# A change to a kernel

A Trainium2 kernel in raw Bass. Each change is traced through the code before it is run; then its result is given, and at the end why.

## The inputs

From the reference program:

~~~python
kernel_name = 'mk_macaron_d4_jaxref_r8_46a4c3'
~~~

The reference program's inputs, by name, type and shape:

~~~text
L0_attn_x: float32 [2, 1024, 128]
L0_attn_log_A: float32 [128]
L0_attn_B_w: float32 [128, 128]
L0_attn_B_b: float32 [128]
L0_attn_C_w: float32 [128, 128]
L0_attn_C_b: float32 [128]
L0_ffn_cn_w1: float32 [128, 128]
L0_ffn_cn_b1: float32 [128]
L0_ffn_cn_w2: float32 [128, 64]
L0_ffn_cn_b2: float32 [64]
L0_ffn_cn_w3: float32 [64, 32]
L0_ffn_cn_b3: float32 [32]
L0_ffn_cn_w4: float32 [32, 1]
L0_ffn_cn_b4: float32 [1]
L0_ffn_gc_w1: float32 [128, 64]
L0_ffn_gc_b1: float32 [64]
L0_ffn_gc_w2: float32 [64, 32]
L0_ffn_gc_b2: float32 [32]
L0_ffn_gc_w3: float32 [32, 1]
L0_ffn_gc_b3: float32 [1]
L0_ffn_adaptive_range: float32 [1]
L1_attn_Wq: float32 [128, 128]
L1_attn_bq: float32 [128]
L1_attn_Wk: float32 [128, 128]
L1_attn_bk: float32 [128]
L1_attn_Wv: float32 [128, 128]
L1_attn_bv: float32 [128]
L1_attn_Wo: float32 [128, 128]
L1_attn_bo: float32 [128]
L1_ffn_router_w: float32 [128, 8]
L1_ffn_up_w: float32 [7, 128, 512]
L1_ffn_gate_w: float32 [7, 128, 512]
L1_ffn_down_w: float32 [7, 512, 128]
L1_ffn_shared_up_w: float32 [128, 512]
L1_ffn_shared_gate_w: float32 [128, 512]
L1_ffn_shared_down_w: float32 [512, 128]
L2_attn_norm_w: float32 [128]
L2_attn_norm_b: float32 [128]
L2_attn_qkv_w: float32 [384, 128]
L2_attn_qkv_b: float32 [384]
L2_attn_proj_w: float32 [128, 128]
L2_attn_proj_b: float32 [128]
L2_ffn_w1_w: float32 [512, 128]
L2_ffn_w1_s: float32 [512]
L2_ffn_w2_w: float32 [512, 128]
L2_ffn_w2_s: float32 [512]
L2_ffn_h1_w: float32 [512, 512]
L2_ffn_h1_s: float32 [512]
L2_ffn_h2_w: float32 [512, 512]
L2_ffn_h2_s: float32 [512]
L2_ffn_w3_w: float32 [128, 512]
L2_ffn_w3_s: float32 [128]
L3_attn_norm1_w: float32 [128]
L3_attn_norm2_w: float32 [128]
L3_attn_g_wq: float32 [128, 128]
L3_attn_g_kv_down: float32 [128, 32]
L3_attn_g_k_up: float32 [32, 32]
L3_attn_g_v_up: float32 [32, 32]
L3_attn_g_wo: float32 [128, 128]
L3_attn_l_wq: float32 [128, 128]
L3_attn_l_wk: float32 [128, 32]
L3_attn_l_wv: float32 [128, 32]
L3_attn_l_wo: float32 [128, 128]
L3_ffn_Wg: float32 [128, 32]
L3_ffn_W1: float32 [32, 128, 64]
L3_ffn_W2: float32 [32, 64, 128]
L3_ffn_W3: float32 [32, 128, 64]
L3_ffn_Ws1: float32 [128, 128]
L3_ffn_Ws2: float32 [128, 128]
L3_ffn_Ws3: float32 [128, 128]
~~~

## The kernel

This version passes the check below. Parts that the changes do not touch are left out, as marked.

~~~python
from contextlib import ExitStack
import numpy as np
import concourse.bass as bass
from concourse import mybir
ALU = mybir.AluOpType
ACT = mybir.ActivationFunctionType
AX = mybir.AxisListType
F32 = mybir.dt.float32
BF16 = mybir.dt.bfloat16
U16 = mybir.dt.uint16
I32 = mybir.dt.int32
P = 128
# ... lines 13 to 16 left out
CH = 512
NC = N // CH
TPC = CH // P
# ... lines 20 to 55 left out
class Core:
    def __init__(self, nc, ctx):
        self.nc, self.ctx = nc, ctx
# ... lines 59 to 66 left out
        self.zero = self.sb(ctx, "zero", [P, 8 * ROW])
# ... lines 68 to 71 left out
        self.psum = ctx.enter_context(nc.psum_tensor("psum", [P, 8, CH], F32))
    def sb(self, ctx, name, shape, dt=F32):
# ... lines 74 to 90 left out
    def constant_products(self, pe, bank, n, at=0, wide=2 * P):
        for _ in range(n):
            pe.matmul(self.psum[:, bank, at:at + wide], self.c("ident"), self.const[:, 0:wide], start=True, stop=True, skip_group_check=True)
# ... lines 94 to 96 left out
class LayerNorm:
    BANKS = (6, 7)
    def __init__(self, core, ctx, tag, banks=BANKS, ahead=0, call=None):
        self.k = core
        self.call = call
        self.banks = banks
# ... lines 103 to 110 left out
        if call is not None:
            self.joined = core.sem(ctx, tag + "joined")
    def join(self, v, c):
        if self.call is None:
# ... lines 115 to 119 left out
    def statistics(self, v, c):
        k = self.k
        tiles = range(TPC * c, TPC * (c + 1))
        if self.call is not None:
# ... lines 124 to 136 left out
    def vector(self, v):
        self.statistics(v, self.ahead)
        for c in range(self.ahead, NC):
            if c + 1 < NC:
                self.statistics(v, c + 1)
            self.normalise(v, c)
# ... lines 143 to 150 left out
    def tensor(self, pe, c):
# ... lines 152 to 154 left out
        for t in range(TPC):
            if c >= self.ahead:
                pe.wait_ge(self.xn_ready, TPC * (c - self.ahead) + t + 1)
            ins = pe.transpose(k.psum[:, self.banks[c % len(self.banks)], t * P:(t + 1) * P], k.xn[:, TPC * c + t, :], k.c("ident"))
        ins.then_inc(self.turned, 1)
    def scalar(self, act, c):
        k = self.k
        act.wait_ge(self.turned, c + 1)
        act.activation(k.xnT[:, c * CH:(c + 1) * CH], k.psum[:, self.banks[c % len(self.banks)], :], ACT.Copy).then_inc(self.xnT_ready, 1)
class Ahead:
    def __init__(self, core, ctx, tag, src, dst, behind=None, rms_eps=None, grow=None, eps=LN_EPS):
# ... lines 166 to 213 left out
class FrontNorm:
    def __init__(self, core, ctx, tag, on_scalar=False, places=PLACES, banks=None, by_vector=()):
        self.k = core
        self.places = places
        self.banks = banks
        self.by_vector = by_vector
        self.minus = core.sb(ctx, tag + "minus", [P, NT]) if on_scalar else None
# ... lines 221 to 224 left out
        self.rstd_ready = core.sem(ctx, tag + "rstd_ready") if on_scalar else self.root_ready
        if on_scalar:
            self.minus_step = core.sem(ctx, tag + "minus_step")
        self.xn_ready = core.sem(ctx, tag + "xn_ready")
        if by_vector:
# ... lines 230 to 234 left out
    def source(self, p, i):
        k = self.k
        if self.banks is None:
            return k.x[:, TPC * self.places[p] + i, :]
        return k.psum[:, self.banks[p], i * P:(i + 1) * P]
    def wait_rows(self, eng, p, n=TPC):
        if p in self.by_vector:
            eng.wait_ge(self.xn_by_vector, TPC * self.by_vector.index(p) + n)
# ... lines 243 to 251 left out
    def pool(self, g, p):
# ... lines 253 to 257 left out
        minus = self.minus is not None and p not in self.by_vector
# ... lines 259 to 266 left out
    def vector(self, v, p, from_x=False):
        k = self.k
        v.wait_ge(self.var_ready, TPC * (p + 1))
        v.wait_ge(self.root_ready, p + 1)
        done = self.xn_by_vector if p in self.by_vector else self.xn_ready
        for i, t in enumerate(self.tiles(p)):
            src = k.x[:, t, :] if from_x else self.source(p, i)
            v.tensor_scalar(k.xn[:, t, :], src, k.meanvar[:, t, 0:1], k.rstd[:, t:t + 1],
                            ALU.subtract, ALU.mult).then_inc(done, 1)
    def scalar(self, act, p):
        k = self.k
        act.wait_ge(self.rstd_ready, p + 1)
        for i, t in enumerate(self.tiles(p)):
            act.activation(k.xn[:, t, :], self.source(p, i), ACT.Identity, bias=self.minus[:, t:t + 1],
                           scale=k.rstd[:, t:t + 1]).then_inc(self.xn_ready, 1)
# ... lines 282 to 287 left out
    def copy(self, act, p, bank, total=None):
        k = self.k
        act.wait_ge(self.turned, p + 1)
        act.activation(k.xnT[:, p * CH:(p + 1) * CH], k.psum[:, bank, :], ACT.Copy, accum_out=total).then_inc(self.xnT_ready, 1)
# ... lines 292 to 304 left out
        a, _ = L0_COLS[name]
# ... lines 306 to 308 left out
def later_loads(core, sp, dram, loads, sorted_x, routed_y, cleared, shared_load):
# ... lines 310 to 314 left out
    for call in range(2):
        for rows in (sorted_x[call], routed_y[call][0:sorted_x[call].shape[0], :]):
            K, W = rows.shape[0] // (8 * P), 8 * rows.shape[1]
            zeros = core.zero[:, 0:W].unsqueeze(1).broadcast_to([P, K, W])
            sp.dma_start(rows.rearrange("(k p r) w -> p k (r w)", p=P, r=8), zeros).then_inc(cleared, 16)
def front_stage(core, w0, w0_in, w0_rest, first, later, tag):
# ... lines 321 to 323 left out
    L2_BANK, L3_BANK, CTX_BANK = 4, 6, 7
    TAIL_BANK = (4, 5, 7, 6)
    SCAN_BANK = (0, 1, 2, 3)
    LAST = (0, 2, 1, 3)
    SUMS = 1.0 / T
    HALF = P // 2
    def w(name, rows=P):
        a, n = L0_COLS[name]
        return w0[0:rows, a:a + n]
    with ExitStack() as ctx:
# ... lines 334 to 340 stand in the diff
        hid2 = core.sb(ctx, tag + "hid2", [P, NC // 2, CH])
        hid3 = core.sb(ctx, tag + "hid3", [64, NC // 2, CH])
        gate = core.sb(ctx, tag + "gate", [P, NC, CH])
        prod = core.sb(ctx, tag + "prod", [P, NC, CH])
        halves = core.sb(ctx, tag + "halves", [P, NC, CH])
        ctx_sum = core.sb(ctx, tag + "ctx_sum", [P, NC])
        g1 = core.sb(ctx, tag + "g1", [64, NB])
        g2 = core.sb(ctx, tag + "g2", [32, NB])
        gth = core.sb(ctx, tag + "gth", [P, NB])
# ... lines 350 to 419 left out
        def _(v):
# ... lines 421 to 426 left out
                s.chain(v.tensor_reduce(behind[:, :], core.c("earlier"), AX.X, ALU.add))
# ... lines 428 to 438 left out
            def decay_row():
                v.wait_ge(decay_ready, 1)
                s.chain(v.tensor_scalar(decay[:, :], decay[:, :], 0.5, 0.5, ALU.mult, ALU.add))
                v.tensor_scalar(decays[:, :], core.zero[:, 0:CH], decay[:, 0:1], None, ALU.add).then_inc(decays_ready, 1)
# ... lines 443 to 508 left out
            v.memset(core.zero[:, :], 0.0).then_inc(core.zero_set, 1)
# ... lines 510 to 524 left out
            joined_statistics(0)
            output(2, 2)
            output(2, 3)
            joined_statistics(1)
            joined_statistics(2)
            joined_statistics(3)
            scan(0)
            scan(1)
            scanned_statistics(0)
# ... lines 534 to 539 stand in the diff
            norms[2].vector(v, 3)
            shifts(1)
            first_cycle(3)
            middle_cycle(4)
            last_cycle(5)
            output(5, 2)
            next_statistics(0)
            product(5, 3)
            output(5, 3)
# ... lines 549 to 552 left out
        def _(pe):
# ... lines 554 to 559 left out
            def layer2(cyc, q):
                for p in (2 * q, 2 * q + 1):
                    pe.wait_ge(hid1_ready, cyc * NC + p + 1)
                    if cyc == CYCLES:
                        pe.wait_ge(kept, TAIL_BANK.index(L2_BANK + q) + 1)
# ... lines 565 to 567 left out
            def layer3(cyc, q):
                a, _ = L0_COLS["cn_w3"]
                pe.wait_ge(hid2_ready, cyc * PAIRS + q + 1)
                if cyc == CYCLES:
                    pe.wait_ge(kept, TAIL_BANK.index(L3_BANK + q) + 1)
                if L3_BANK + q == CTX_BANK:
# ... lines 574 to 582 left out
            def global_layer(call, i):
                name, rows, cols, src = (("gc_w1", 128, 64, ctx_sum), ("gc_w2", 64, 32, g1), ("gc_w3", 32, 128, g2))[i]
                dst = core.psum[0:cols, CTX_BANK, NB * i:NB * (i + 1)]
# ... lines 586 to 590 left out
                if call:
                    pe.wait_ge(kept, TAIL_BANK.index(CTX_BANK) + 1)
# ... lines 593 to 619 left out
            def open_with_x(call, p):
                cyc = CYCLES * (call + 1) - 1
                bank = TAIL_BANK[p]
                if bank < L3_BANK:
                    pe.wait_ge(hid2_ready, cyc * PAIRS + bank - L2_BANK + 1)
                else:
                    pe.wait_ge(hid3_ready, cyc * PAIRS + bank - L3_BANK + 1)
                if call:
                    pe.wait_ge(kept, p + 1)
                pe.matmul(core.psum[:, bank, :], core.c("ident"), x_of(p), start=True, stop=False, skip_group_check=True)
            def add_output(cyc, p):
                pe.wait_ge(out_ready, outs(cyc, p))
                for t in range(TPC):
# ... lines 633 to 638 stand in the diff
            def output_bias(p):
                row = w("C_b", 1).unsqueeze(1).broadcast_to([1, TPC, D])
                norms[1].wait_rows(pe, p)
                pe.matmul(core.psum[:, TAIL_BANK[p], :].rearrange("p (t d) -> p t d", d=D), core.c("ones")[0:1, :], row,
                          start=False, stop=False, skip_group_check=True)
            def output_product(p):
                pe.wait_ge(h_ready, p + 1)
                for t in range(TPC):
                    ins = pe.matmul(core.psum[:, TAIL_BANK[p], t * P:(t + 1) * P], h[:, p, t * P:(t + 1) * P], w("C_wT"),
# ... lines 648 to 660 stand in the diff
            head(0)
            cycle(1)
            layer4(1, 1)
            cycle(2)
            pe.wait_ge(w0_rest, 16)
            pe.wait_ge(core.const_in, 16)
            pe.wait_ge(halved, 1)
            open_with_x(0, 0)
            layer4(2, 1)
            add_output(2, 0)
            open_with_x(0, 1)
            add_output(2, 1)
            open_with_x(0, 2)
            add_output(2, 2)
# ... lines 675 to 694 stand in the diff
            layer1(3, 0)
            layer1(3, 1)
            norms[2].turn(pe, 2, 2)
            norms[2].turn(pe, 3, 3)
            head(3)
            cycle(4)
            layer4(4, 1)
            cycle(5)
# ... lines 703 to 711 left out
            core.constant_products(pe, SCAN_BANK[0], 4)
        @block.scalar
        def _(act):
            def global_net(call, layer):
                act.wait_ge(ctx_pe, 3 * call + layer + 1)
                if layer == 0:
                    ins = act.activation(g1[:, :], core.psum[0:64, CTX_BANK, 0:NB], ACT.Gelu, bias=w("gc_b1", 64), scale=SUMS)
                elif layer == 1:
                    ins = act.activation(g2[:, :], core.psum[0:32, CTX_BANK, NB:2 * NB], ACT.Gelu, bias=w("gc_b2", 32))
                else:
                    act.wait_ge(half_ready, 2)
                    ins = act.activation(gth[:, :], core.psum[:, CTX_BANK, 2 * NB:3 * NB], ACT.Tanh, bias=half_b[:, 1:2], scale=0.5)
# ... lines 724 to 737 left out
            def sums_of(p):
                return ctx_sum[:, p:p + 1]
            def keep(call, p):
                if call == 0:
                    norms[2].wait_rows(act, p)
                else:
                    act.wait_ge(back, NC + LAST.index(p) + 1)
                    if p in NEXT:
                        act.wait_ge(norms[3].var_ready, TPC * (NEXT.index(p) + 1))
                act.activation(x_of(p), core.psum[:, TAIL_BANK[p], :], ACT.Copy).then_inc(kept, 1)
# ... lines 748 to 778 left out
            norms[0].copy(act, 0, 0, sums_of(0))
            norms[0].copy(act, 1, 1, sums_of(1))
            act.wait_ge(w0_in, 16)
            gelu1(0, 0)
            norms[0].copy(act, 2, 2, sums_of(2))
            gelu1(0, 1)
            norms[0].copy(act, 3, 3, sums_of(3))
# ... lines 786 to 791 left out
            norms[1].copy(act, 0, SCAN_BANK[0])
            norms[1].scalar(act, 1)
            input_bias(0)
            norms[1].copy(act, 1, SCAN_BANK[1])
            norms[1].scalar(act, 2)
            input_bias(1)
            norms[1].copy(act, 2, SCAN_BANK[2])
            norms[1].scalar(act, 3)
            input_bias(2)
            norms[1].copy(act, 3, SCAN_BANK[3])
# ... lines 802 to 816 stand in the diff
            cycle(5)
            for p in range(NC):
                keep(1, p)
def top1_stage(core, ahead, w1, w1_in, dram_experts, shared, shared_in, sorted_x, routed_y, cleared, scattered, returned, call, tag, later=False, last_work=None):
    nc = core.nc
    E, HT = 8, 4
    H = HT * P
    GATE_AT, UP_AT, DOWN_AT = 0, H, 2 * H
    BLOCKS = (N + (E - 1) * (P - 1)) // P
# ... lines 826 to 833 left out
    with ExitStack() as ctx:
# ... lines 835 to 923 left out
        def _(act):
# ... lines 925 to 953 left out
            if last_work is not None:
                last_work(act)
        @block.tensor
        def _(pe):
# ... lines 958 to 1065 left out
            core.constant_products(pe, HIDT, 9 if later else 3)
# ... lines 1067 to 1176 left out
def mlp_stage(core, w2, w2_in, tag, ahead, norms, call=None):
# ... lines 1178 to 1193 left out
    with ExitStack() as ctx:
# ... lines 1195 to 1256 left out
        def _(act):
# ... lines 1258 to 1268 left out
            def keep(u, p, which, read_by):
                for j in range(HALF):
                    act.wait_ge(product_pe, multiplied(u, p, j))
                    if u and read_by is not None:
                        act.wait_ge(summed, sum_of(u - 1, read_by, j))
                    dst = kept[:, which, j, :] if which < 2 else result(u, HALF + j, 1)
                    act.activation(dst, core.psum[:, BANK_A + j, :], ACT.Copy).then_inc(kept_ready, 1)
            def gelu(u, row, side, which=None):
                scale = ("sh1", "sh2")[u // 2]
                for j in range(HALF):
                    dst = result(u, HALF * row + j, side)
                    if which is None:
# ... lines 1281 to 1286 left out
            for u in range(UNITS):
                keep(u, P1, 0, C11)
                gelu(u, 0, 0, C11)
                keep(u, P6, 1, C21)
                keep(u, P5, 2, None)
# ... lines 1292 to 1295 left out
        def _(pe):
# ... lines 1297 to 1372 left out
            core.constant_products(pe, BANK_A, 11 if call is not None else 6)
        @block.vector
        def _(v):
# ... lines 1376 to 1379 left out
            if call is not None:
# ... lines 1381 to 1393 left out
            for c in range(NC):
                for j in range(HT):
                    n = c * HT + j
                    if call is not None and n == 1:
                        ln.statistics(v, 2)
                    if call is not None and n == 2:
# ... lines 1400 to 1470 left out
    def __init__(self, core, ctx, tag, src, dst, rms=False, eps=LN_EPS, ahead=0, grow=None):
# ... lines 1472 to 1500 left out
    def vector(self, v):
        self.statistics(v, self.ahead)
        for c in range(self.ahead, NC):
            if c + 1 < NC:
                self.statistics(v, c + 1)
            self.normalise(v, c)
# ... lines 1507 to 1531 left out
    def scalar(self, act, c, gain=1.0, bias=0.0):
        k = self.k
        act.wait_ge(self.turned, c + 1)
        act.activation(k.xnT[:, c * CH:(c + 1) * CH], k.psum[:, self.BANKS[c % 2], :], ACT.Identity, bias=bias, scale=gain).then_inc(self.xnT_ready, 1)
class Stacks:
    PARTS = 3
    GUARDS = slice(96, 96 + PARTS)
    def __init__(self, core, ctx, tag, sems, scratch, rows, key_shape, ring, ahead, pair=1):
# ... lines 1540 to 1548 left out
    def blank(self, sp, zero, blanked):
        unused = slice(self.PARTS ** 2 * HD, P)
        k = self.ks[unused, :, :, :].rearrange("r s h t -> r (s h t)") if len(self.ks.shape) == 4 else self.ks[unused, :, :].rearrange("r s t -> r (s t)")
        for rows in (self.qs[unused, :, :, :, :].rearrange("r s f h t -> r (s f h t)"), k):
            dst = rows.bitcast(F32).rearrange("r (n c) -> r n c", c=CH)
            sp.dma_start(dst, zero[unused, 0:CH].unsqueeze(1).broadcast_to(dst.shape)).then_inc(blanked, 16)
# ... lines 1555 to 1567 left out
        step, odd = divmod(c, self.pair)
# ... lines 1569 to 1597 left out
    def scalar(self, act, p):
        for i, step in enumerate(self.steps):
            source = self.stacks.last[i]
            if p:
                act.wait_ge(self.rest_ready[i], p)
                source = self.rest[i]
            elif step >= 2:
                act.wait_ge(self.spilled[i][step % 2], 16 * (self.stacks.PARTS, self.stacks.pair)[i] * (step // 2))
            act.activation(self.parts[i][:, p, step % 2, :], source, ACT.Copy).then_inc(self.part_ready[i], 1)
    def vector(self, v, p):
        for i, step in enumerate(self.steps):
            v.wait_ge(self.part_ready[i], p)
            if p > 1:
                v.wait_ge(self.rest_ready[i], p - 1)
            v.tensor_tensor(self.rest[i], self.stacks.last[i] if p == 1 else self.rest[i], self.parts[i][:, p - 1, step % 2, :],
                            ALU.subtract).then_inc(self.rest_ready[i], 1)
# ... lines 1614 to 1618 left out
class Split:
# ... lines 1620 to 1652 left out
    def sync_all(self, sp):
        half = NC // NB
        self.stacks.blank(sp, self.k.zero, self.blanked)
# ... lines 1656 to 1662 left out
class BankSplit:
    PARTS = 3
    def __init__(self, core, ctx, tag, banks, stacks):
        self.k, self.banks, self.stacks = core, banks, stacks
# ... lines 1667 to 1675 left out
    def part(self, act, step, p, i):
# ... lines 1677 to 1682 left out
        act.activation(self.parts[i][:, p, step % 2, :], self.banks[i][step % 2], ACT.Copy).then_inc(self.part_ready[i], 1)
    def subtract(self, pe, step, p, i):
        n = self.banks[i][step % 2].shape[0]
        pe.wait_ge(self.part_ready[i], self.PARTS * step + p)
        pe.matmul(self.banks[i][step % 2], self.minus[0:n, 0:n], self.parts[i][:, p - 1, step % 2, :], start=False, stop=True,
# ... lines 1688 to 1690 left out
    def sync_all(self, sp):
        half = NC // NB
        self.stacks.blank(sp, self.k.zero, self.blanked)
# ... lines 1694 to 1714 left out
    def scalar(self, act):
        act.wait_ge(self.w3_in, 16)
        for f, name in enumerate(("cos", "sin")):
            for g in range(GROUP):
                dst = self.wide[:, f, :, g * GROUP * HD:(g + 1) * GROUP * HD].rearrange("p k (d h) -> p k d h", h=GROUP)
                src = self.w(name).rearrange("p (k d) -> p k d", d=HD).unsqueeze(3).broadcast_to([P, self.TILES, HD, GROUP])
                act.activation(dst, src, ACT.Copy).then_inc(self.wide_ready, 1)
def rope_project_stage(core, w3, w3_in, rope, v_all, stacks, tag):
# ... lines 1723 to 1730 left out
    with ExitStack() as ctx:
        ln = LayerNorm(core, ctx, tag, banks=(NORM_BANK, V_BANK, NORM_BANK, NORM_BANK))
# ... lines 1733 to 1757 left out
        def _(pe):
# ... lines 1759 to 1773 left out
            for i in range(2):
                pe.matmul(totals[i], core.zero[0:1, 0:P], core.zero[0:1, 0:CH], start=True, stop=True).then_inc(seeded, 1)
# ... lines 1776 to 1803 left out
            core.constant_products(pe, NORM_BANK, 8)
# ... lines 1805 to 1884 left out
def attend_guarded_stage(core, late_load, masks, masks_in, v_all, stacks, ones, w_out, w_out_in, b_out, out, tag, norms):
# ... lines 1886 to 1893 left out
    LAG = 2
    SLOTS = 3
    MAX_BANK = (3, 4, 5)
    O_BANK = (6, 7)
# ... lines 1898 to 1947 left out
    with ExitStack() as ctx:
# ... lines 1949 to 2062 left out
                        values_in(n + 1)
        @block.tensor
        def _(pe):
            pe.wait_ge(masks_in, 16)
            pe.wait_ge(w_out_in, 16)
            pe.matmul(core.psum[:, O_BANK[1], 0:D], b_out[0], b_out[1], start=True, stop=True).then_inc(bias_pe, 1)
            def bank_of(i):
                if i >= len(MAX_BANK):
                    pe.wait_ge(max_read, i - len(MAX_BANK) + 1)
# ... lines 2072 to 2077 stand in the diff
                last = hi == (qt + 1) * P
                for k, hh in enumerate(range(h0, h0 + heads)):
                    end = k == heads - 1
                    ins = by_quarters(pe, bank[:, k * wide:(k + 1) * wide], qs[0:ROWS, n % RING, qt // KPH, hh, qt % KPH * P:(qt % KPH + 1) * P], ks[0:ROWS, n % RING, hh, lo:hi],
                                      start=k == 0, stop=end and not last)
                    if last:
                        ins = by_quarters(pe, bank[:, (k + 1) * wide - P:(k + 1) * wide], mask("ident"), mask("future_key"), start=False, stop=end)
                ins.then_inc(max_pe, 1)
            def max_turn(i, n, half):
# ... lines 2087 to 2097 left out
            def scores(n, u):
# ... lines 2099 to 2105 left out
                if count >= SLOTS:
                    pe.wait_ge(probs_ready, count - SLOTS + 1)
                bank = core.psum[:, count % SLOTS, :]
# ... lines 2109 to 2170 left out
            core.constant_products(pe, MAX_BANK[0], 3)
            for b in range(BLOCKS - LAG, BLOCKS):
                values(GROUPS - 1, b)
            core.constant_products(pe, MAX_BANK[0], 1)
            turn(GROUPS - 1, 1)
            core.constant_products(pe, MAX_BANK[0], 1)
            pe.wait_ge(o_ready, 2 * GROUPS)
            project_turn(NC - 1, O_BANK[1])
            core.constant_products(pe, MAX_BANK[0], 1)
            project(NC - 1, O_BANK[0])
        @block.scalar
        def _(act):
            def exps(n, u):
# ... lines 2184 to 2189 left out
                src = core.psum[:, count % SLOTS, 0:heads * wide].rearrange("p (h q) -> p h q", q=wide)
# ... lines 2191 to 2284 left out
def attend_causal_stage(core, masks, masks_in, v_all, stacks, w_out, w_out_in, out, tag, norms):
# ... lines 2286 to 2292 left out
    LAG = 2
    SLOTS = 3
    O_BANK = (6, 7)
# ... lines 2296 to 2312 left out
    with ExitStack() as ctx:
# ... lines 2314 to 2319 left out
        keep = core.sb(ctx, tag + "keep", [P, P])
# ... lines 2321 to 2371 left out
        def _(pe):
            pe.wait_ge(w_out_in, 16)
            def scores(n, u):
# ... lines 2375 to 2379 left out
                if count >= SLOTS:
                    pe.wait_ge(probs_ready, count - SLOTS + 1)
                for hh in range(h0, h0 + heads):
                    bank, off = place(hh, heads, wide, count % SLOTS)
                    end = hh == h0 + heads - 1 or place(hh + 1, heads, wide, count % SLOTS)[0] != bank
# ... lines 2385 to 2440 left out
                        c, half = PROJECT[n, b - 1]
                        project(c, O_BANK[half])
            for b in range(BLOCKS - LAG, BLOCKS):
                values(GROUPS - 1, b)
            core.constant_products(pe, 0, 1)
            turn(GROUPS - 1, 1)
            core.constant_products(pe, 0, 1)
            pe.wait_ge(o_ready, 2 * GROUPS)
# ... lines 2449 to 2455 stand in the diff
                b, h0, heads = units[u]
                half, kt, at, wide, diagonal = blocks[b]
                count = n * UNITS + u
                if u == first_unit[b] and n * BLOCKS + b >= PROBS:
                    act.wait_ge(pv_pe, n * BLOCKS + b - PROBS + 1)
                act.wait_ge(score_pe, count + 1)
                at_bank = 2 * (count % SLOTS)
                if heads == 2:
# ... lines 2464 to 2484 left out
        def _(v):
# ... lines 2486 to 2490 left out
            def mask_probs(n, b):
                v.wait_ge(probs_ready, n * UNITS + first_unit[b + 1])
                part = probs[:, (n * BLOCKS + b) % PROBS, :, 0:P]
                v.tensor_tensor(part, part, keep[:, :].unsqueeze(1).broadcast_to([P, G, P]), ALU.mult).then_inc(masked, 1)
# ... lines 2495 to 2505 left out
            v.tensor_scalar(keep[:, :], mask("past_query"), -1.0, None, ALU.is_ge).then_inc(keep_ready, 1)
# ... lines 2507 to 2541 left out
def attend_band_stage(core, masks, masks_in, v_all, stacks, window, w_out, w_out_in, out, also, tag):
# ... lines 2543 to 2550 left out
    REACH = SUB + window
# ... lines 2552 to 2556 left out
    LAG = 2
    SLOTS = 2
    TURN_BANK, Y_BANK, O_BANK = 4, 5, 6
    PROJECT = {GPB * UNITS + 1: 0, GPB * UNITS + 4: 1}
    with ExitStack() as ctx:
# ... lines 2562 to 2567 left out
        keep = core.sb(ctx, tag + "keep", [P, REACH])
# ... lines 2569 to 2613 left out
        def _(pe):
            def scores(step):
# ... lines 2616 to 2618 left out
                if step >= SLOTS:
                    pe.wait_ge(probs_ready, step - SLOTS + 1)
                for i in range(PER_UNIT):
                    for j in range(4):
# ... lines 2623 to 2625 left out
                        dst = core.psum[rows, step % SLOTS * PER_UNIT + i, 0:WIDE].rearrange("p (h q) -> p h q", q=REACH)
# ... lines 2627 to 2662 left out
                for t in range(TPC):
                    ins = pe.transpose(core.psum[:, bank, t * P:(t + 1) * P], otok[:, TPC * c + t, :], core.c("ident"))
                ins.then_inc(oT_pe, 1)
            def project(c, bank):
                pe.wait_ge(oT_ready, c + 1)
                for t in range(TPC):
                    ins = pe.matmul(core.psum[:, bank, t * P:(t + 1) * P], core.xnT[:, c * CH + t * P:c * CH + (t + 1) * P], w_out, start=True, stop=True)
                ins.then_inc(y_pe, 1)
# ... lines 2671 to 2676 stand in the diff
                    values(step - LAG)
                if u == 0 and n:
                    turn(n - 1, 0)
                if u == 2 and n:
                    turn(n - 1, 1)
                if step in PROJECT:
                    c = PROJECT[step]
                    pe.wait_ge(o_ready, 2 * GPB - 1 + c)
                    project_turn(c, TURN_BANK)
# ... lines 2686 to 2696 left out
            project_turn(NC - 2, TURN_BANK)
# ... lines 2698 to 2704 left out
        def _(act):
# ... lines 2706 to 2714 left out
            for step in range(STEPS):
# ... lines 2716 to 2719 left out
                src = core.psum[:, step % SLOTS * PER_UNIT:(step % SLOTS + 1) * PER_UNIT, 0:WIDE]
# ... lines 2721 to 2727 left out
                if step - 1 in PROJECT:
                    copy_turned(PROJECT[step - 1], TURN_BANK)
            copy_o(GROUPS - 1, 1)
            copy_turned(NC - 2, TURN_BANK)
            copy_turned(NC - 1, 0)
        @block.vector
        def _(v):
# ... lines 2735 to 2752 left out
            for j in range(SUBS):
                rows = slice(SUB * j, SUB * (j + 1))
                v.tensor_scalar(keep[rows, :], masks[rows, a + SUB * j:a + SUB * j + REACH], -1.0, None, ALU.is_ge).then_inc(keep_ready, 1)
# ... lines 2756 to 2758 left out
            for step in range(STEPS):
# ... lines 2760 to 2762 left out
                v.tensor_tensor(part, part, keep[:, :].unsqueeze(1).broadcast_to([P, PER_UNIT * G, REACH]), ALU.mult).then_inc(masked, 1)
# ... lines 2764 to 2776 left out
def channels_stage(core, w4, w4_in, xr, tag, norms):
# ... lines 2778 to 2780 left out
    S_BANK, M_BANK = (4, 5), (6, 7)
# ... lines 2782 to 2784 left out
    with ExitStack() as ctx:
# ... lines 2786 to 2821 left out
            for norm in following:
                norm.pool(g, 0)
        @block.tensor
        def _(pe):
            pe.wait_ge(w4_in, 16)
            def score(t):
                pe.wait_ge(qk_ready, t + 1)
                ins = pe.matmul(core.psum[:, S_BANK[t // KT], 0:D], qk[:, t, 0, :], qk[:, t, 1, :], start=t % KT == 0, stop=t % KT == KT - 1)
                if t % KT == KT - 1:
# ... lines 2831 to 2836 stand in the diff
                if c >= 2:
                    pe.wait_ge(v_ready, c - 1)
                pe.matmul(core.psum[:, 2 + c % 2, :], w("vT"), core.xnT[:, c * CH:(c + 1) * CH], start=True, stop=True).then_inc(v_pe, 1)
                for t in range(TPC * c, TPC * (c + 1)):
                    if t >= 2:
                        pe.wait_ge(qk_ready, t - 1)
                    dst = core.psum[:, t % 2, 0:2 * D]
                    pe.matmul(dst, core.xnT[:, t * P:(t + 1) * P], w("qkT"), start=True, stop=True).then_inc(qk_pe, 1)
                    if t:
# ... lines 2846 to 2860 left out
            core.constant_products(pe, S_BANK[0], 3)
        @block.scalar
        def _(act):
# ... lines 2864 to 2868 left out
            for b in range(NB):
                act.wait_ge(most_ready, b + 1)
                act.activation(prob[:, b, :], core.psum[:, S_BANK[b], 0:D], ACT.Exp, bias=most[:, b:b + 1], scale=SCALE,
# ... lines 2872 to 2876 left out
        def _(v):
# ... lines 2878 to 2889 left out
            for b in range(NB):
                v.wait_ge(score_pe, b + 1)
                s.chain(v.tensor_reduce(most[:, b:b + 1], core.psum[:, S_BANK[b], 0:D], AX.X, ALU.max))
# ... lines 2893 to 2908 left out
def top4_stage(core, ahead, w5, w5_in, dram_experts, dram_factor, tag, norm=None, last_work=None, dram_out=None):
# ... lines 2910 to 2915 left out
    LAG = EARLY - NC
# ... lines 2917 to 2920 left out
    SLOTS, FACTORS, PRODS, HIDS = 6, 3, LAG + 2, 4
    LOGITS, RANKS, TOTALS, TURNED = 3, 3, 2, 2
    def g_bank(n):
        return 4 + 2 * (n % 2)
# ... lines 2925 to 2933 left out
    with ExitStack() as ctx:
        ln = LayerNorm(core, ctx, tag, banks=(0, 1), ahead=ahead)
# ... lines 2936 to 2947 left out
        before = core.sb(ctx, tag + "before", [P, P])
# ... lines 2949 to 2951 left out
        slot = core.sb(ctx, tag + "slot", [P, SLOTS, 3, P])
# ... lines 2953 to 2970 left out
        slot_in = [core.sem(ctx, f"{tag}slot_in{s}") for s in range(SLOTS)]
# ... lines 2972 to 2982 left out
        if dram_out is not None:
            stored = core.sem(ctx, tag + "stored")
        if last_work is not None:
# ... lines 2986 to 3010 left out
        def _(sp):
            def weights(pair):
                if pair >= SLOTS:
                    sp.wait_ge(down_pe, (pair - SLOTS + 2) * NC)
                sp.dma_start(slot[:, pair % SLOTS, :, :], dram_experts[pair]).then_inc(slot_in[pair % SLOTS], 16)
# ... lines 3016 to 3022 left out
            for pair in range(SLOTS):
# ... lines 3024 to 3031 left out
            for pair in range(PAIRS):
                if pair + FACTORS < PAIRS:
                    factors(pair + FACTORS)
                if pair + SLOTS < PAIRS:
                    weights(pair + SLOTS)
            if dram_out is not None:
                out = dram_out.rearrange("(t p) d -> p t d", p=P)
# ... lines 3039 to 3043 left out
        def _(act):
            def evacuate(n):
# ... lines 3046 to 3048 left out
                act.activation(silu[:, n % 2, :], core.psum[:, g_bank(n), :], ACT.Silu).then_inc(silu_ready, 1)
# ... lines 3050 to 3066 left out
            if last_work is not None:
                last_work(act, wide_made)
        @block.tensor
        def _(pe):
# ... lines 3071 to 3090 left out
            def up(n):
                c, pair = chunk_of(n), pair_of(n)
                sl = shared[:, :, :] if pair < 0 else slot[:, pair % SLOTS, :, :]
                if n == 0:
                    pe.wait_ge(shared_in, 16)
                elif c == 0:
                    pe.wait_ge(slot_in[pair % SLOTS], 16 * (pair // SLOTS + 1))
# ... lines 3098 to 3100 left out
                pe.matmul(core.psum[:, g_bank(n), :], sl[:, 0, :], xc, start=True, stop=True).then_inc(gate_pe, 1)
# ... lines 3102 to 3106 left out
            def down(n):
                c, pair = chunk_of(n), pair_of(n)
                if pair < 0:
                    pe.wait_ge(early_ready, n + 1)
                    left, weights = prod[:, n % PRODS, :], shared[:, 2, :]
                else:
                    pe.wait_ge(hid_ready, n - NC + 1)
                    left, weights = hid[:, n % HIDS, :], slot[:, pair % SLOTS, 2, :]
                for t in range(TPC):
                    ins = pe.matmul(core.psum[:, c, t * P:(t + 1) * P], left[:, t * P:(t + 1) * P], weights,
                                    start=pair < 0 and t == 0, stop=False, skip_group_check=True)
                ins.then_inc(down_pe, 1)
# ... lines 3119 to 3124 stand in the diff
            ln.tensor(pe, 2)
            logits(1)
            up(1)
            ln.tensor(pe, 3)
            logits(2)
            up(2)
            logits(3)
            for n in (3, 4, 5):
                up(n)
# ... lines 3134 to 3155 left out
            if dram_out is None:
                core.constant_products(pe, g_bank(0), 3)
# ... lines 3158 to 3160 left out
            v.tensor_tensor(before[:, :], core.c("earlier"), core.c("ones"), ALU.subtract).then_inc(before_set, 1)
# ... lines 3162 to 3241 left out
class TurnTable:
# ... lines 3243 to 3245 left out
    def __init__(self, core, ctx, tag, w5, kind):
        self.src = w5[:, L3_COLS[kind + "cos"][0]:L3_COLS[kind + "cos"][0] + 2 * self.TILES * HD]
        self.turn_by = core.sb(ctx, tag + "turn_by", [P, 2, self.TILES, HD * GROUP])
        self.table = core.sb(ctx, tag + "table", [P, self.TILES, 2, self.QK])
    def scalar(self, act, wide_made, nth):
        wide, n = self.turn_by, 2 * self.TILES * HD
        by_tile = self.src.unsqueeze(2).broadcast_to([P, n, GROUP])
        act.activation(wide[:, :, :, :].rearrange("p f k (d h) -> p (f k d) h", h=GROUP), by_tile, ACT.Copy).then_inc(wide_made, 1)
        act.wait_ge(wide_made, nth)
        for f in range(2):
            dst = self.table[:, :, f, :].rearrange("p k (g r) -> p k g r", r=HD * GROUP)
            act.activation(dst, wide[:, f, :, :].unsqueeze(2).broadcast_to([P, self.TILES, self.HN // GROUP, HD * GROUP]), ACT.Copy)
def gqa_project_stage(core, w5, w5_in, table, v_all, stacks, xr, kind, tag):
# ... lines 3259 to 3267 left out
    with ExitStack() as ctx:
        if kind == "g":
# ... lines 3270 to 3279 left out
        sp_ = BankSplit(core, ctx, tag, [[core.psum[0:n, bank, :] for bank in banks] for n, banks in ((D, (4, 6)), (PAIR * VW, (5, 7)))], stacks)
        stacks.last = [sp_.banks[0][(NC - 1) % 2], sp_.banks[1][(NC // PAIR - 1) % 2]]
        both = core.sb(ctx, tag + "both", [P, TPC, 2, QK])
# ... lines 3283 to 3297 left out
        if kind == "g":
# ... lines 3299 to 3308 left out
        QKV_BANK, Q_BANK, K_BANK = (0, 1, 2, 3), (4, 6), (5, 7)
# ... lines 3310 to 3312 left out
        def _(g):
            sp_.pool(g)
            ln.pool(g)
            if kind == "g":
# ... lines 3317 to 3324 left out
            sp_.sync_all(sp)
        @block.tensor
        def _(pe):
            pe.wait_ge(w5_in, 16)
            if kind == "g":
                pe.transpose(core.psum[0:LATENT, DOWN_BANK, 0:P], w("g_down"), core.c("ident")).then_inc(down_pe, 1)
                ln.tensor(pe, 0)
                pe.wait_ge(down_ready, 1)
                a = L3_COLS["g_k"][0]
# ... lines 3334 to 3339 stand in the diff
                pe.matmul(core.psum[:, QKV_BANK[t % TPC], 0:WIDE], core.xnT[:, t * P:(t + 1) * P], weights, start=True, stop=True).then_inc(qkv_pe, 1)
            def project(c):
                for t in range(TPC * c, TPC * (c + 1)):
                    project_tile(t)
            def turn(c):
                pe.wait_ge(heads_ready, c + 1)
                if c == 0:
                    pe.wait_ge(sp_.minus_ready, 1)
                if c == 1:
# ... lines 3349 to 3367 left out
            if kind == "l":
                ln.tensor(pe, 0)
            ln.tensor(pe, 1)
            if kind == "g":
# ... lines 3372 to 3381 left out
            project_tile(3 * TPC + 2)
            subtract(0, 2)
            project_tile(3 * TPC + 3)
            turn(1)
            for c in range(1, NC - 1):
                subtract(c, 1)
                if c == NC - 2:
                    core.constant_products(pe, QKV_BANK[0], 4, CH - P, P)
                subtract(c, 2)
# ... lines 3391 to 3396 stand in the diff
            gain = w("norm1" if kind == "g" else "norm2")
            def values(k):
                t = 2 * k
                act.wait_ge(turned_by, k + 1)
                bank = QKV_BANK[t % TPC]
                act.activation(v_all[:, t:t + 2, :], core.psum[:, bank:bank + 2, 2 * QK:WIDE], ACT.Copy).then_inc(v_ready, 1)
            def part(c, p):
                sp_.part(act, c, p, 0)
                step, odd = divmod(c, PAIR)
# ... lines 3406 to 3419 left out
            if kind == "g":
# ... lines 3421 to 3428 left out
            if kind == "l":
# ... lines 3430 to 3454 left out
            act.activation(early[:, :], core.zero[:, 0:1], ACT.Exp)
        @block.vector
        def _(v):
# ... lines 3458 to 3462 left out
            def products(c, k):
# ... lines 3464 to 3467 left out
                bank = QKV_BANK[2 * k]
# ... lines 3469 to 3517 left out
def build(nc, dram, dram_out):
    with ExitStack() as ctx:
        core = Core(nc, ctx)
# ... lines 3521 to 3534 left out
        scratch = [nc.dram_tensor("scratch_q", (NB, HALVES, GPB * HD, Split.PARTS, GROUP * CH), BF16, kind="Internal").ap(),
                   nc.dram_tensor("scratch_k", (Split.PARTS, NB, P, T), BF16, kind="Internal").ap()]
        scratch3 = [scratch[0], nc.dram_tensor("scratch_k3", (Split.PARTS, NB, 4 * HD, T), BF16, kind="Internal").ap()]
# ... lines 3538 to 3545 left out
        sorted_x = [nc.dram_tensor(f"sorted_x{call}", ((BLOCKS + 2) * P, ROW), F32, kind="Internal").ap() for call in range(2)]
        routed_y = [nc.dram_tensor(f"routed_y{call}", (N + P + BLOCKS * P, D), F32, kind="Internal").ap() for call in range(2)]
        cleared = core.weight_sem(ctx, "cleared")
        core.routed_in = [core.weight_sem(ctx, f"routed_in{c}") for c in range(NC)]
        core.x_in = [core.weight_sem(ctx, f"x_in{c}") for c in range(NC)]
        core.ident_in = core.weight_sem(ctx, "ident_in")
        core.const_in = core.weight_sem(ctx, "const_in")
        w0_rest = core.weight_sem(ctx, "w0_rest")
        shared_in = core.weight_sem(ctx, "shared_in")
        core.doubled = core.weight_sem(ctx, "doubled")
        core.zero_set = core.weight_sem(ctx, "zero_set")
        core.mhalf_set = core.weight_sem(ctx, "mhalf_set")
        core.numbered = core.weight_sem(ctx, "numbered")
# ... lines 3559 to 3580 left out
        factors = nc.dram_tensor("factors", (32, N), F32, kind="Internal").ap()
        xr = core.sb(ctx, "gl_xr", [P, NT, D])
        tables = {kind: TurnTable(core, ctx, kind + "p_", w5, kind) for kind in "gl"}
        def latent_norm(ctx):
            return Ahead(core, ctx, "gp_n_", core.x, xr, grow=1.0 + RMS_EPS, eps=LN_EPS * RMS_EPS)
        def both_tables(act, wide_made):
            for i, kind in enumerate("gl"):
                tables[kind].scalar(act, wide_made, i + 1)
# ... lines 3589 to 3591 left out
        for kind in "gl":
            with ExitStack() as actx:
                v_all = core.sb(actx, kind + "_v_all", [P, NT, 32])
                tag, ring = (("ga_", 3), ("la_", 4))[kind == "l"]
                stacks = Stacks(core, actx, tag, sems[tag], scratch3, (P, 2 * 4 * HD), [T], ring, 1, pair=2)
                gqa_project_stage(core, w5, w5_in, tables[kind].table, v_all, stacks, xr, kind, kind + "p_")
                if kind == "g":
# ... lines 3599 to 3601 left out
        top4_stage(core, 0, w5, w5_in, dram["experts3"], factors, "t2_", dram_out=dram_out)
# ... lines 3603 to 3636 left out
        both = np.concatenate([w, shared[None]])
# ... lines 3638 to 3698 left out
def kernel(**inputs):
# ... lines 3700 to 3703 left out
    dram = {k[:-5]: nc.dram_tensor(k, v.shape, mybir.dt.from_np(v.dtype), kind="ExternalInput").ap() for k, v in arrays.items()}
    out = nc.dram_tensor("out_dram", (NB, T, D), F32, kind="ExternalOutput").ap()
# ... lines 3706 to 3708 left out
~~~

## The check

Each version is built for the chip and then run in the instruction-level simulator with its race detector on. The run must end, and the outputs must be finite and agree with the reference within bounds. A version can fail by a data race, a semaphore race, a deadlock, NaN or inf, wrong values, a read of memory that it has not written, or a refusal by the build. The simulator fills memory that was never written with NaN and refuses most reads of bytes that still belong to an earlier tile. The race detector takes semaphore waits and drains, with what follows from them, as order. Queue order serves between TensorE's matmuls and transposes, except in the row-tile case below; on another engine it does not order a compute instruction's write after an earlier compute instruction's read, whatever the distance. It also counts as data races, when nothing orders them, two engines on one PSUM bank and 32-partition quadrant, reads included; two matmuls from different row tiles of one tiling mode into one bank and quadrant; and two Pool instructions in which different Q7 cores both read or both write the same 16 partitions, the cores being counted from each operand's start partition. A wait on an engine's compute instruction covers its earlier compute instructions. Most reads of SBUF or PSUM bytes last written under another tensor's name are refused, padding included.

## Change 1, to the kernel above

~~~diff
--- before.py
+++ after.py
@@ -334,7 +334,7 @@
         NEXT = (0, 2)
         norms = [FrontNorm(core, ctx, tag + "n0_"),
                  FrontNorm(core, ctx, tag + "n1_", on_scalar=True, banks=TAIL_BANK),
-                 FrontNorm(core, ctx, tag + "n2_", on_scalar=True, banks=TAIL_BANK, by_vector=(2, 3)),
+                 FrontNorm(core, ctx, tag + "n2_", on_scalar=True, banks=TAIL_BANK, by_vector=(1, 2, 3)),
                  FrontNorm(core, ctx, tag + "n3_", places=[PLACES[p] for p in NEXT], banks=[TAIL_BANK[p] for p in NEXT])]
         half = core.sb(ctx, tag + "half", [P, P])
         hid1 = core.sb(ctx, tag + "hid1", [P, NC, CH])
@@ -534,6 +534,7 @@
             scan(2)
             scanned_statistics(1)
             scan(3)
+            norms[2].vector(v, 1)
             scanned_statistics(2)
             scanned_statistics(3)
             norms[2].vector(v, 2)
@@ -633,6 +634,9 @@
                     ins = pe.matmul(core.psum[:, TAIL_BANK[p], t * P:(t + 1) * P], out(p)[:, t * P:(t + 1) * P], half[:, :],
                                     start=False, stop=True, skip_group_check=True)
                 ins.then_inc(back, 1)
+            def zero_products(n):
+                for _ in range(n):
+                    pe.matmul(core.psum[:, CTX_BANK, 0:2 * P], core.zero[:, 0:P], core.zero[:, P:3 * P], start=True, stop=True)
             def input_product(p):
                 pe.wait_ge(norms[1].xnT_ready, p + 1)
                 pe.matmul(core.psum[:, SCAN_BANK[p], :], w("B_wT"), out(p), start=True, stop=True).then_inc(bx_pe, 1)
@@ -648,13 +652,14 @@
                                     start=False, stop=True, skip_group_check=True)
                 ins.then_inc(y_pe, 1)
             pe.wait_ge(core.zero_set, 1)
-            for _ in range(5):
-                pe.matmul(core.psum[:, CTX_BANK, 0:2 * P], core.zero[:, 0:P], core.zero[:, P:3 * P], start=True, stop=True)
+            zero_products(6)
             pe.wait_ge(core.ident_in, 16)
             norms[0].turn(pe, 0, 0)
+            zero_products(1)
             pe.wait_ge(w0_in, 16)
             layer1(0, 0)
             norms[0].turn(pe, 1, 1)
+            zero_products(1)
             layer1(0, 1)
             norms[0].turn(pe, 2, 2)
             norms[0].turn(pe, 3, 3)
@@ -675,20 +680,20 @@
             open_with_x(0, 3)
             add_output(2, 3)
             norms[1].turn(pe, 0, SCAN_BANK[0])
+            output_bias(0)
             input_product(0)
             norms[1].turn(pe, 1, SCAN_BANK[1])
+            output_bias(1)
             input_product(1)
             norms[1].turn(pe, 2, SCAN_BANK[2])
-            output_bias(0)
             output_product(0)
             input_product(2)
+            output_bias(2)
             norms[1].turn(pe, 3, SCAN_BANK[3])
-            output_bias(1)
             output_product(1)
             input_product(3)
-            output_bias(2)
+            output_bias(3)
             output_product(2)
-            output_bias(3)
             norms[2].turn(pe, 0, 0)
             output_product(3)
             norms[2].turn(pe, 1, 1)
@@ -802,15 +807,14 @@
             input_bias(3)
             norms[2].scalar(act, 0)
             norms[2].copy(act, 0, 0, sums_of(0))
-            norms[2].scalar(act, 1)
             norms[2].copy(act, 1, 1, sums_of(1))
+            keep(0, 0)
             gelu1(3, 0)
-            keep(0, 0)
             gelu1(3, 1)
+            norms[2].copy(act, 2, 2, sums_of(2))
             keep(0, 1)
-            norms[2].copy(act, 2, 2, sums_of(2))
+            norms[2].copy(act, 3, 3, sums_of(3))
             keep(0, 2)
-            norms[2].copy(act, 3, 3, sums_of(3))
             keep(0, 3)
             head(3)
             cycle(4)
@@ -2072,6 +2076,8 @@
                 return core.psum[:, MAX_BANK[i % len(MAX_BANK)], :]
             def max_unit(i, n, unit):
                 qt, lo, hi, h0, heads = unit
+                if 3 <= i < 12:
+                    core.constant_products(pe, SLOTS - 1, 1)
                 pe.wait_ge(stack_in[n % RING], STACK * (n // RING + 1))
                 bank = bank_of(i)
                 wide = hi - lo
@@ -2449,7 +2455,7 @@
             project_turn(NC - 1, O_BANK[1])
             core.constant_products(pe, 0, 1)
             project(NC - 1, O_BANK[0])
-            core.constant_products(pe, 0, 1)
+            core.constant_products(pe, 0, 3)
         @block.scalar
         def _(act):
             def exps(n, u):
@@ -2671,6 +2677,8 @@
             for step in range(STEPS):
                 n, u = divmod(step, UNITS)
                 scores(step)
+                if step == 0:
+                    core.constant_products(pe, TURN_BANK, 2)
                 if step == LAG:
                     core.constant_products(pe, TURN_BANK, 4)
                 if step >= LAG:
@@ -2831,6 +2839,8 @@
                     ins.then_inc(score_pe, 1)
             ln.tensor(pe, 0)
             for c in range(NC):
+                if c + 1 == NC - 1:
+                    core.constant_products(pe, S_BANK[1], 5)
                 if c + 1 < NC:
                     ln.tensor(pe, c + 1)
                 pe.wait_ge(ln.xnT_ready, c + 1)
@@ -3119,6 +3129,8 @@
             if dram_out is not None:
                 core.constant_products(pe, g_bank(0), 7)
             ln.tensor(pe, 0)
+            if dram_out is not None:
+                core.constant_products(pe, g_bank(0), 2)
             ln.tensor(pe, 1)
             logits(0)
             up(0)
@@ -3334,6 +3346,8 @@
                 pe.matmul(core.psum[:, UP_BANK, 0:3 * VW], down_turned[:, :], w5[0:LATENT, a:a + 3 * VW], start=True, stop=True).then_inc(up_pe, 1)
             def project_tile(t):
                 pe.wait_ge(ln.xnT_ready, t // TPC + 1)
+                if t >= TPC and t % 2 == 0:
+                    core.constant_products(pe, QKV_BANK[0], 2, CH - P, P)
                 if t >= TPC:
                     pe.wait_ge(turned_by, (t - TPC) // 2 + 1)
                     pe.wait_ge(v_ready, (t - TPC) // 2 + 1)
@@ -3391,6 +3405,7 @@
                 if c == NC - 2:
                     core.constant_products(pe, QKV_BANK[0], 6, CH - P, P)
                 turn(c + 1)
+            core.constant_products(pe, QKV_BANK[0], 3 if kind == "l" else 1, CH - P, P)
         @block.scalar
         def _(act):
             act.wait_ge(w5_in, 16)
~~~

### Trace

**Step 1. Hunks.**
- a. `norms[2]` gets `by_vector=(1, 2, 3)`: counts of `xn_ready`, `xn_by_vector`.
- b. `norms[2].vector(v, 1)` added: reads bank 5, writes `xn`.
- c. `zero_products` 6, 1, 1: bank 7, columns 0:256.
- d. `output_bias(p)` moved earlier: banks 4, 5, 7, 6.
- e. ScalarE: `norms[2].scalar(act, 1)` removed; `keep` and `copy` reordered.
- f. `max_unit`, i = 3..11: filler into bank 2.
- g. Causal tail: 3 fillers, bank 0.
- h. Band, step 0: fillers, bank 4.
- i. Channels, c = 2: fillers, bank 5.
- j. `top4_stage`: 2 more fillers, bank 4.
- k. `project_tile`, even t ≥ 4: fillers into bank 0, columns 384:512, placed before the `turned_by` and `v_ready` waits.
- l. gqa tail: fillers, bank 0.

The Trainium skill, "PSUM — Partial Sum Buffer", states that two engines collide on one bank and quadrant even at disjoint columns, and that a starting matmul clears the written-bits of its whole bank.

**Step 2. Semaphore counts (a, b, e).** With TPC = 4, `wait_rows` for p = 1, 2, 3 waits `xn_by_vector` ≥ 4, 8, 12. VectorE runs `vector(v, 1)`, `vector(v, 2)`, `vector(v, 3)` in that order, four increments each, so the counts match. `xn_ready` of `norms[2]` now reaches only 4, from `scalar(act, 0)`. The else branch of `wait_rows` and most of the body of `pool` are left out.

**Step 3. `vector(v, 1)` on bank 5.** It waits `var_ready` ≥ 8 and `root_ready` ≥ 2. Its own queue has already run `scanned_statistics(1)`, so the first can be met. Could ScalarE read bank 5 at the same time? `keep(0, 1)` starts with `norms[2].wait_rows(act, 1)`, now ≥ 4 on `xn_by_vector`, which puts it after all four reads. The removed `scalar(act, 1)` takes along the wait `rstd_ready` ≥ 2, which guarded only its own operands. `copy(act, 1, 1, …)` waits `turned` ≥ 2, which needs `turn(pe, 1, 1)` and so `vector(v, 1)`; none of these waits on a later ScalarE instruction in the printed lines. No cycle appears.

**Step 4. ScalarE order (e).** `keep` still runs p = 0, 1, 2, 3, so `kept` counts keep their meaning. `copy` still runs 0..3 for `xnT_ready`. `copy(act, 2, 2)` needs `turn(pe, 2, 2)`, issued after `layer1(3, 0)` and `layer1(3, 1)`; the first printed wait on `kept` is in `layer2` at `cyc == CYCLES`, inside `head(3)`, after both turns. The order is satisfiable.

**Step 5. `output_bias` (d).** It accumulates into `TAIL_BANK[p]` after `norms[1].wait_rows(pe, p)`, and that wait covers ScalarE's normalising read of the same bank. VectorE's statistics precede that read through `rstd_ready`. Does any starting matmul clear the bank between bias and `output_product`? `input_product` and `turn` use `SCAN_BANK` 0..3, not 4..7. The sum is unchanged.

**Step 6. `zero_products` (c).** Both additions come before `head(0)`. The readers of bank 7 in `global_net` wait `ctx_pe`, raised by TensorE instructions issued later. `core.zero` is covered by `pe.wait_ge(core.zero_set, 1)`. This closes.

**Step 7. Hunks f to j.**
- f: bank 2 is the score slot `count % SLOTS` = 2, read by `exps`. Whether i = 3..11 all precede the first `scores` is in lines left out.
- g: two more copies of an instruction at the same place, after the same waits.
- h: at step 0 no `turn` has been issued, and `copy_turned` waits on later TensorE work.
- i: `S_BANK[1]` = 5 is opened by `score(t)` with `start=t % KT == 0` at t = KT. The filler is issued at the top of c = 2, before tile 8. The value of KT and the call of `score` are left out.
- j: bank 4 is `g_bank(0)`; `up(0)` comes later with `start=True`, and `ln` uses banks 0 and 1.

**Step 8. `project_tile` (k), who touches bank 0.** `QKV_BANK = (0, 1, 2, 3)`, so tile t goes to bank t % 4. ScalarE's `values(k)` has t = 2k, waits `turned_by` ≥ k + 1, and reads `psum[:, bank:bank + 2, 2 * QK:WIDE]` on all 128 partitions. For k = 0, 2, 4, 6 these are banks 0 and 1. VectorE's `products(c, k)` uses `QKV_BANK[2 * k]`, bank 0 for k = 0. The filler writes bank 0, all 128 partitions, with `start=True`.

**Step 9. First trip, t = 4.** TensorE order:
1. `wait_ge(ln.xnT_ready, 2)`
2. two fillers into bank 0
3. `wait_ge(turned_by, 1)`, `wait_ge(v_ready, 1)`
4. the matmul into bank 0

The waits in item 3 release bank 0 from its readers, and they now come after the new write. Does `xnT_ready` ≥ 2 order the filler instead? That is the ScalarE copy of chunk 1. It covers `values(0)` only if ScalarE issues `values(0)` before that copy; the ScalarE order is left out. This trip stays open.

**Step 10. Middle trip, t = 6.** TensorE has written tile 4 into bank 0 and tile 5 into bank 1, each raising `qkv_pe`. Waits passed so far: `xnT_ready` ≥ 2, `turned_by` ≥ 1, `v_ready` ≥ 1. The fillers then write bank 0. The readers of tiles 4 and 5 are the VectorE products of pair 2 and `values(2)`, which signal `turned_by` = 3 and `v_ready` = 3. TensorE waits for those only at t = 8, where (8 − 4) // 2 + 1 = 3. `values(2)` cannot precede the copy that raises `xnT_ready` to 2, because tile 4 itself needs that count. So the filler does not follow these reads.

Can the reads follow the filler? That would need them to wait for a TensorE increment issued after it, `qkv_pe` ≥ 7 or later. `values(2)` waits only `turned_by` ≥ 3. The VectorE wait is in lines left out; the pairwise counts `(t - TPC) // 2 + 1` and `bank = QKV_BANK[2 * k]` show the work is handed over two tiles at a time, and no printed line ties pair 2 to tile 6. The write and the reads share bank 0 and all four quadrants without an order.

**Step 11. Later trips.** t = 8: fillers precede `v_ready` ≥ 3, the wait that frees bank 0 from `values(2)`; of that call's own waits only `xnT_ready` ≥ 3 stands before them. t = 10 repeats step 10 with pair 4, and t = 14 does so at least for the VectorE products of pair 6, for which no later `project_tile` wait exists. The values themselves survive if WIDE ≤ 384, since every matmul there starts its own group, so the fault is the bank conflict.

**Step 12. Tail (l).** These fillers follow the last `turn(c + 1)`, which waits `heads_ready`. Whether that covers `values(6)` depends on lines left out. It comes after k in any case.

**Step 13. Weighing.** The front-stage changes close on printed waits, with most of `pool` unseen. Hunks f and i are undecided by the printed lines, and would be bank conflicts or wrong sums if faulty. Hunk k adds TensorE writes to bank 0 ahead of the only waits that order it against ScalarE and VectorE reads, at t = 6, 10, 14 and likely 4, 8, 12. The forecast is a data race, a PSUM bank conflict on bank 0 in `gqa_project_stage`.

Verdict before the run: it fails with a data race (chance of passing: 14 in 100).

### Result

The version failed with a data race.

~~~text
PsumBankConflict: PSUM bank conflict (core 0): PE WRITE(psum) and the earlier DVE READ(psum) both use PSUM bank 0, partitions 0-31, and nothing orders them: the earlier instruction is DVE instruction #1636 and engine PE is only synchronized with DVE instructions through #1635.
Prior Instruction I-18769 : DVE TensorTensor wait:S[gp_qkv_pe]>=2 out=[dt.float32@gp_both_set:[[1280, 128], [1, 640]]] in=[dt.float32@psum_set:[[4096, 128], [512, 2], [1, 320]], dt.float32@gp_table_set:[[2560, 128], [1, 640]]] op=AluOpType.mult  update:S[gp_turned_by]++1
Current Instruction I-18522 :  PE Matmult wait:S[gp_xnT_ready]>=2 out=[dt.float32@psum_set+384:[[4096, 128], [1, 128]]] in=[dt.float32@const_set:[[544, 128], [1, 128]], dt.float32@const_set:[[544, 128], [1, 128]]] start_tensor_calc=True stop_tensor_calc=True tile_size=(128, 128) tile_position=(0, 0) 
~~~

## Trying a fix

Step 9, with step 10: the bank 0 write at column 384, behind only `gp_xnT_ready` ≥ 2, meets DVE #1636, which raises `gp_turned_by`; PE knows #1635. Moving it below both waits mends even tiles 4, 8, 12; 6, 10, 14 also need the tile's own bank.

~~~diff
--- before.py
+++ after.py
@@ -3347,9 +3347,9 @@
             def project_tile(t):
                 pe.wait_ge(ln.xnT_ready, t // TPC + 1)
-                if t >= TPC and t % 2 == 0:
-                    core.constant_products(pe, QKV_BANK[0], 2, CH - P, P)
                 if t >= TPC:
                     pe.wait_ge(turned_by, (t - TPC) // 2 + 1)
                     pe.wait_ge(v_ready, (t - TPC) // 2 + 1)
+                    if t % 2 == 0:
+                        core.constant_products(pe, QKV_BANK[t % TPC], 2, CH - P, P)
                 pe.matmul(core.psum[:, QKV_BANK[t % TPC], 0:WIDE], core.xnT[:, t * P:(t + 1) * P], weights, start=True, stop=True).then_inc(qkv_pe, 1)
             def project(c):
~~~

Each filler now writes the bank that its tile's matmul writes next, after the waits that already guard that matmul, and the readers of the new pair wait for later products. No count or space changes, and the starting matmul overwrites its columns. The gqa tail stays behind existing bank 0 fillers. The remaining risk is a fault hidden in a later stage, or the left-out parts around hunks f and i; it looks small. Chance of passing: 86 in 100.

The patched version passed the check.

The run confirms that the check accepts the patched version, though it was not run on a chip. The patch cures the fault and keeps every filler; those at t = 6, 10 and 14 move to bank 2 and all now follow the waits. The forecast's "the starting matmul overwrites its columns" is false: 320 columns plus the 32 of `v_all` make WIDE 352, below 384. That later pairs' readers wait alike was a guess at left-out lines.

## Why change 1 failed

The rule, from the check and the Trainium skill, "PSUM — Partial Sum Buffer": two engines on one bank and 32-partition quadrant need an order, even at disjoint columns. Before the change, the first write into each reused bank was the projection matmul, behind both the `turned_by` and the `v_ready` wait.

A chip is exposed too: if the accesses overlap in time, that page reports `PSUM_COLLISION`, status 1004, and mostly wrong read data.

The trace in hindsight. Steps 8 to 10 decided it. Step 9 held the reported trip, t = 4, but tested only ScalarE's `values(0)` and left it open, where the message names VectorE's read. Step 10 argued from t = 6 and inferred the left-out VectorE wait; `qkv_pe` ≥ 2 agrees with a handover by pairs. The conflicts claimed for t = 6 and later were not run separately, and the patched version has no such placement.

Steps 2, 4, 5, 7 and 12 rested on left-out lines. Those hunks, including f, i and l, stand in the patched version, which passed as a whole; no run tested one of them alone.

To carry over. When a filler matmul is added into unused columns of a PSUM bank that holds live results, list every VectorE and ScalarE reader of that bank. Check from the first trip on that each read is ordered against the filler, for instance by a wait that covers the reader, directly or through another engine, and stands before the filler, or by the reader's wait for the increment of a TensorE matmul that comes with or after the filler. Disjoint columns give no protection within a bank and quadrant.
